# A change to a kernel

A Trainium2 kernel in raw Bass. Each change is traced through the code before it is run; then its result is given, and at the end why.

## The inputs

From the reference program:

~~~python
kernel_name = 'mk_lm_tower_d1_tok_ids1024_r4_fee1c9'
_drawn_inputs = setup_inputs
def setup_inputs(seed: int=0):
    np.random.seed(seed)
    _w = jnp.asarray
    def _rec_inputs():
        import jax
        import jax.numpy as jnp
        _rk = jax.random.key(seed)
        x = jax.random.randint(jax.random.fold_in(_rk, 1), (8, 256), 0, 31993, jnp.int32)
        return x
    x = _rec_inputs()
    def _L0_tok_setup():
        import jax, jax.numpy as jnp
        import numpy as np
        VOCAB_SIZE = 8000
        EMBED_DIM = 256
        def _trunc_normal(key, shape, lo=-3.0, hi=3.0):
            return jax.random.truncated_normal(key, lo, hi, shape, dtype=jnp.float32)
        key = jax.random.key(seed)
        k_x, k_w = jax.random.split(key)
        x = jax.random.randint(k_x, (4, 512), 0, VOCAB_SIZE, dtype=jnp.int64 if jax.config.read('jax_enable_x64') else jnp.int32)
        embeddings = _trunc_normal(k_w, (VOCAB_SIZE, EMBED_DIM))
        return {'x': x, 'embeddings': embeddings}
    _L0_tok_all = _L0_tok_setup()
    _L0_tok_in = {k: v for k, v in _L0_tok_all.items() if k in ('embeddings',)}
    del _L0_tok_all
    def _L0_attn_setup():
        import jax, jax.numpy as jnp
        import numpy as np
        N_HEADS = 16
        def _rotate_half(t):
            shp = t.shape
            t2 = t.reshape(*shp[:-1], shp[-1] // 2, 2)
            return jnp.stack((-t2[..., 1], t2[..., 0]), axis=-1).reshape(shp)
        key = jax.random.key(seed)
        k1, k2, k3 = jax.random.split(key, 3)
        B, N, D = (2, 512, 256)
        x = jax.random.normal(k1, (B, N, D), dtype=jnp.float32)
        w_qkv = jax.random.normal(k2, (D, 3 * D), dtype=jnp.float32) * D ** (-0.5)
        w_proj = jax.random.normal(k3, (D, D), dtype=jnp.float32) * D ** (-0.5)
        return {'x': x, 'w_qkv': w_qkv, 'w_proj': w_proj}
    _L0_attn_all = _L0_attn_setup()
    _L0_attn_in = {k: v for k, v in _L0_attn_all.items() if k in ('w_qkv', 'w_proj')}
    del _L0_attn_all
    def _L0_ffn_setup():
        import jax, jax.numpy as jnp
        import numpy as np
        B, S, H, E = (2, 2048, 256, 8)
        SCALE = 0.5
        key = jax.random.key(seed)
        k1, k2 = jax.random.split(key)
        x = jax.random.normal(k1, (B, S, H), dtype=jnp.float32)
        gate_w = jax.random.normal(k2, (E, H), dtype=jnp.float32) * 0.02
        coeff = SCALE * (1.0 + 0.05 * jnp.arange(E, dtype=jnp.float32))
        expert_w = coeff[:, None, None] * jnp.eye(H, dtype=jnp.float32)
        return {'x': x, 'gate_w': gate_w, 'expert_w': expert_w}
    _L0_ffn_all = _L0_ffn_setup()
    _L0_ffn_in = {k: v for k, v in _L0_ffn_all.items() if k in ('gate_w', 'expert_w')}
    del _L0_ffn_all
    return {'x': x, 'L0_tok_embeddings': _L0_tok_in['embeddings'], 'L0_attn_w_qkv': _L0_attn_in['w_qkv'], 'L0_attn_w_proj': _L0_attn_in['w_proj'], 'L0_ffn_gate_w': _L0_ffn_in['gate_w'], 'L0_ffn_expert_w': _L0_ffn_in['expert_w']}
def setup_inputs(seed=0):
    import zlib
    import numpy as np
    out = dict(_drawn_inputs(seed))
    spreads = {}
    factors = {}
    for name, (base, spread) in spreads.items():
        noise = np.random.default_rng([zlib.crc32(name.encode()), seed]).standard_normal(out[name].shape)
        drawn = base * np.exp(spread * noise) if base else spread * noise
        out[name] = jnp.asarray(drawn.astype(out[name].dtype))
    for name, factor in factors.items():
        out[name] = (out[name] * factor).astype(out[name].dtype)
    return out
~~~

## The kernel

This version passes the check below. Parts that the changes do not touch are left out, as marked.

~~~python
from contextlib import ExitStack
import numpy as np
import concourse.bass as bass
from concourse import mybir
F32 = mybir.dt.float32
F32R = mybir.dt.float32r
I32 = mybir.dt.int32
U32 = mybir.dt.uint32
ALU = mybir.AluOpType
ACT = mybir.ActivationFunctionType
AX = mybir.AxisListType
P = 128
# ... lines 13 to 15 left out
N_EXP = 8
STACKS = 3
VALS = 3
ROUTED = 6
BLOCKS = ROUTED * 2 + N_EXP - 1
PAIRS = (BLOCKS + 1) // 2
REGION = (ROUTED * 2 + 1) * P
NOWHERE = 1 << 30
def rope_tables(n, hd):
# ... lines 25 to 29 left out
    both = np.stack([cos, sin], axis=1).astype(np.float32)
    return np.ascontiguousarray(both.reshape(n // P, P, 2, hd).transpose(1, 0, 2, 3))
def position_tables(n_rows):
# ... lines 33 to 35 left out
    flat = [e, e * REGION - 1, np.arange(ROUTED * 2) * P, (e[None, :] <= e[:, None]).reshape(-1), j,
            (j[:, None] * P + e[None, :] * REGION).reshape(-1), e * n_rows]
    flat = np.concatenate(flat)[None, :].repeat(P, 0)
    return np.ascontiguousarray(np.concatenate([flat, p + 1, p + P * np.arange(ROUTED * 2)[None, :]], 1).astype(np.float32))
def tower(nc, x, emb, w_qkv, w_proj, gate_w, expert_w, rope, ramp, out):
    NB, N, _ = out.shape
    V, D = emb.shape
    HD = rope.shape[3]
    NH = D // HD
    NT = N // P
    C = D // P
    GROUPS = NH // 4
    SCALE = float(HD) ** -0.5
    KS = 3 * HD
    KM = KS + 2
    assert NT == 2 and C == 2 and NH == 16 and HD == 16 and NB % 2 == 0
    with ExitStack() as ctx:
# ... lines 53 to 56 left out
        def sem(name):
            return ctx.enter_context(nc.semaphore(name))
        rope_sb = sb("rope_sb", [P, NT, 2, HD])
        tables = sb("tables", [P, ramp.shape[1]])
        at = np.cumsum([0, N_EXP, N_EXP, ROUTED * NT, N_EXP * N_EXP, BLOCKS, BLOCKS * N_EXP, N_EXP, 1, ROUTED * NT])
        ramp_sb, tab_start, tab_full, tab_lower, tab_block, tab_row, tab_column, tab_next, tab_ids = [
            tables[:, int(a):int(z)] for a, z in zip(at, at[1:])]
# ... lines 64 to 76 left out
        ids = sb("ids", [P, NB * NT], I32)
        h0 = sb("h0", [P, NB * NT, D])
# ... lines 79 to 85 left out
        ROW = 2 * D + 4
        with ExitStack() as late:
            def over(name, shape, dt=F32):
                return late.enter_context(nc.sbuf_tensor(name, shape, dt))
            blank = over("blank", [P, ROW])
            blank_at = over("blank_at", [P, N_EXP], U32)
            n_rows = over("n_rows", [P, N_EXP])
            fuller = over("fuller", [P, N_EXP, ROUTED * NT])
# ... lines 94 to 107 left out
            block_column = over("block_column", [P, BLOCKS], I32)
            result = [over(f"result{i}", [P, 2, D]) for i in range(2)]
            res = over("res", [P, NT, D])
        rope_a = sb("rope_a", [P, NT, 2 * NH, HD])
        rope_b = sb("rope_b", [P, NT, 2 * NH, HD])
        qk = sb("qk", [P, NT, 4, HD, 8])
        parts = sb("parts", [P, 2, 4, N], F32R)
        Q_LOW, Q_HIGH, K_HIGH, K_LOW = range(4)
        with nc.sbuf_tensor("ew_raw", [P, C, N_EXP * D], F32) as ew_raw:
            pass
        late_stacks = sb("late_stacks", [P, 8, 2, N], F32R)
        stacks = [sb(f"stacks{i}", [P, 8, 2, N], F32R) for i in range(2)] + [late_stacks]
        vals = [sb(f"vals{i}", [P, NT, NH, STRIP]) for i in range(VALS)]
        block_high = [stacks[0][:, 2 * i, :, :].rearrange("p j n -> p (j n)") for i in range(2)]
        block_low = [stacks[0][:, 2 * i + 1, :, :].rearrange("p j n -> p (j n)") for i in range(2)]
# ... lines 123 to 130 left out
        o_rs = sb("o_rs", [P, NT, NH])
        o_n = sb("o_n", [P, NT, NH, HD])
# ... lines 133 to 145 left out
        ends = [tab_start] + [sb(f"ends{b}", [P, N_EXP])[:, :] for b in range(ROUTED)]
        row_no = sb("row_no", [P, NT])
        row_at = sb("row_at", [P, ROUTED, NT], U32)
# ... lines 149 to 156 left out
        wide_raw = ew_raw[:, :, :].rearrange("p c n -> p (c n)")
        fetched = [[wide_raw[:, (2 * i + j) * ROW:(2 * i + j + 1) * ROW] for j in range(2)] for i in range(3)]
        sorted_rows = nc.dram_tensor("sorted_rows", [N_EXP * REGION, ROW], F32, kind="Internal").ap()
# ... lines 160 to 169 left out
        ids_in, rope_in, wp_in, ew_in, gw_in = map(sem, "ids_in rope_in wp_in ew_in gw_in".split())
        wqkv_in = [sem(f"wqkv_in{c}") for c in range(C)]
        gathered = [sem(f"gathered{b}") for b in range(NB)]
        h_zero, filled, pool_filled, ident_ok, identr_ok = map(sem, "h_zero filled pool_filled ident_ok identr_ok".split())
        wqkv_h_ok, wqkv_l_ok, wp_h_ok, wp_l_ok = map(sem, "wqkv_h_ok wqkv_l_ok wp_h_ok wp_l_ok".split())
        ew_h_ok, ew_l_ok, gw_h_ok, gw_l_ok = map(sem, "ew_h_ok ew_l_ok gw_h_ok gw_l_ok".split())
        f_stats, f_moments, f_var, f_rstd, f_normed = map(sem, "f_stats f_moments f_var f_rstd f_normed".split())
        xt_ps, xh_ok, xl_ok, v_ps, v_ok, qk_ps = map(sem, "xt_ps xh_ok xl_ok v_ps v_ok qk_ps".split())
        roped, rotated, qkt_ps, qkh_ok, qkl_ok, ones_ok = map(
            sem, "roped rotated qkt_ps qkh_ok qkl_ok ones_ok".split())
        ones_in = sem("ones_in")
        stack_in = sem("stack_in")
        s_ps, max_ok, mh_ok, ml_ok, mt_ps, mt_ok = map(sem, "s_ps max_ok mh_ok ml_ok mt_ps mt_ok".split())
        m_in = [sem("m_in0"), sem("m_in1")]
        t_ps, exp_ok, o_ps, o_ok = map(sem, "t_ps exp_ok o_ps o_ok".split())
        ot_ps, ors_ok, on_ok, ont_ps, oh_ok, ol_ok, proj_ps, h1_ok = map(
            sem, "ot_ps ors_ok on_ok ont_ps oh_ok ol_ok proj_ps h1_ok".split())
        g_stats, g_moments, g_var, g_rstd, g_normed, base_ok = map(
            sem, "g_stats g_moments g_var g_rstd g_normed base_ok".split())
        yt_ps, yh_ok, yl_ok, gate_ps, gate_ok, gatet_ps, score_ok, top_ok, at_ok, mask_ok = map(
            sem, "yt_ps yh_ok yl_ok gate_ps gate_ok gatet_ps score_ok top_ok at_ok mask_ok".split())
        exp_ps, acc_ok, res_ok, out_ok = map(sem, "expert_ps acc_ok res_ok out_ok".split())
# ... lines 192 to 198 stand in the diff
        routed_out = [sem("routed_out0"), sem("routed_out1")]
        SLOTS = 16
        VISITS = 8
        UNITS = 8
        FRONT = dict(stats=-8, norm=-6, x=-5, x_low=-4, qk0=-3, qk1=-1, rotate0=-2, rotate1=0, t0=1, low0=2, t1=3, low1=4, v=5)
        EARLY = dict(stats=-8, norm=-6, x=-5, x_low=-4, qk0=-3, qk1=-2, rotate0=-2, rotate1=-1, t0=0, low0=1, t1=1, low1=2, v=3)
        SECOND = dict(stats=-13, norm=-13, x=-12, x_low=-11, qk0=-10, qk1=-9, rotate0=-9, rotate1=-8, t0=-6, low0=-5, t1=-5,
# ... lines 206 to 211 stand in the diff
            return k < 4
        def front(k, what):
# ... lines 214 to 220 stand in the diff
            return 0 <= b + k < NB
        def steps(step):
            for b in range(-3, NB + 2):
                step(b, b % 2)
        def front_bank(k, t):
            return e_bank if early(k) and t == 1 else f_bank
        def first(b):
            return b == -2
        def second(b):
            return b == -1
        def score_pair(b, v):
            return t_pair if b == 0 and v % 2 else s_pair
        def maxima_slot(b):
            return 9 if b < 3 else 11
        def place(h):
            return 64 * (h % 2), h // 2
        def head(h):
            return 8 * (h % 2) + h // 2
        expert_banks = [e_bank, f_bank] + s_bank
        turn_bank = [f_bank, e_bank]
# ... lines 241 to 249 stand in the diff
        def fetches(m):
            return sum(16 * len(blocks_of(i)) for i in range(m % 3, m + 1, 3))
# ... lines 252 to 261 stand in the diff
            if value > 0:
                engine.wait_ge(semaphore, value)
        block = ctx.enter_context(nc.Block())
        @block.sync
        def _(sp):
            sp.sem_inc(out_ok, 16)
            sp.dma_start(ids[:, :], x).then_inc(ids_in, 16)
            for c in range(C):
                sp.dma_start(wqkv_raw[:, c, :], w_qkv[c * P:(c + 1) * P, :]).then_inc(wqkv_in[c], 16)
            sp.dma_start(rope_sb[:, :, :, :], rope).then_inc(rope_in, 16)
            sp.dma_start(tables[:, :], ramp).then_inc(rope_in, 16)
            sp.dma_start(gw_raw[:, :, :], gate_w).then_inc(gw_in, 16)
# ... lines 274 to 280 stand in the diff
                    r = 64 * half + KS
                    sp.dma_start(stacks[b % STACKS][r:r + 2, 4 * u:4 * u + 4, 0, :].bitcast(F32),
                                 max_rows[8 * half:8 * half + 8, u, :].bitcast(F32)).then_inc(m_in[u], 16)
            def restack(b):
                wait(sp, qkl_ok, b * NT + NT)
# ... lines 286 to 303 stand in the diff
                    sp.wait_ge(routed_out[(m - 3) % 2], sent(m - 3))
                for j in blocks_of(m):
                    row = sp.value_load(block_row[0:1, j:j + 1], min_val=0, max_val=N_EXP * REGION - P)
                    sp.dma_start(fetched[m % 3][j % 2], sorted_rows[bass.ds(row, P), :]).then_inc(block_in[m % 3], 16)
            def store(b):
# ... lines 309 to 319 stand in the diff
                    maximum(b + 1, 0)
# ... lines 321 to 326 stand in the diff
            def ones_rows(i):
# ... lines 328 to 334 stand in the diff
            for m in (PAIRS - 2, PAIRS - 1):
                sp.wait_ge(routed_out[m % 2], sent(m))
        @block.gpsimd
        def _(pool):
            g = nc.gpsimd
            pool.sem_inc(res_ok, 1)
            g.memset(ident[:, :], 0.0).then_inc(pool_filled, 1)
            g.memset(neg_half[:, :], -0.5).then_inc(pool_filled, 1)
            pool.wait_ge(pool_filled, 2)
            g.affine_select(out=ident[:, :], in_=ident[:, :], compare_op=ALU.not_equal, fill=1.0, base=0,
                            pattern=[[-1, P]], channel_multiplier=1).then_inc(ident_ok, 1)
# ... lines 346 to 350 left out
                g.affine_select(out=upper[:, :], in_=upper[:, :], compare_op=ALU.is_ge, fill=0.0, base=0,
                                pattern=[[1, P]], channel_multiplier=-1).then_inc(upper_ok, 1)
            def number_rows(b):
                wait(pool, rows_out[b % 2], 16 * NT * (b // 2))
                g.tensor_scalar(row_ids[b % 2], tab_ids[:, b * NT:(b + 1) * NT].rearrange("p (t o) -> p t o", o=1)
                                .broadcast_to([P, NT, ROW - 2 * D]), 0.0, None, ALU.add).then_inc(row_ids_ok, 1)
            def send_rows(b):
                wait(pool, row_at_ok, b + 1)
                wait(pool, row_ids_ok, b + 1)
                wait(pool, base_ok, b + 1)
                for t in range(NT):
# ... lines 362 to 373 stand in the diff
            def send_results(m):
                wait(pool, block_ok, m + 1)
                for j in blocks_of(m):
                    g.indirect_dma_start(out.rearrange("b n d -> (b n) d"),
                                         bass.IndirectOffsetOnAxis(ap=fetched[m % 3][j % 2][:, 2 * D:2 * D + 1].bitcast(U32), axis=0),
                                         result[m % 2][:, j % 2, :], None, bounds_check=NB * N - 1,
                                         oob_is_err=False).then_inc(routed_out[m % 2], 16)
            def gather(b):
                for j in range(b * NT, (b + 1) * NT):
                    pool.wait_ge(h_zero, b + 1)
                    g.indirect_dma_start(h0[:, j, :], None, emb, bass.IndirectOffsetOnAxis(ap=ids[:, j:j + 1], axis=0),
# ... lines 385 to 406 left out
            def finish(b):
                wait(pool, acc_ok, (b - ROUTED) * 16 + 17)
                wait(pool, out_ok, (b - ROUTED) * 16 + 16)
                g.tensor_tensor(res[:, :, :], acc[:, 0, :, :], acc[:, 1, :, :], ALU.add).then_inc(res_ok, 1)
            def expert_weights(ks):
                for k in ks:
                    pool.wait_ge(ew_h_ok, k + 1)
                    w = slice(k % 4 * 2 * D, (k % 4 + 1) * 2 * D)
                    g.tensor_tensor(ew_l[:, k // 4, w], ew_raw[:, k // 4, w], ew_h[:, k // 4, w].bitcast(F32),
                                    ALU.subtract).then_inc(ew_l_ok, 1)
# ... lines 417 to 420 left out
            def step(b, p):
                for s in range(SLOTS):
                    g_at = SLOTS * b + s
# ... lines 424 to 426 left out
                    for k in batches(front, "stats", g_at):
                        f_rs_of(k)
                    for k in batches(post, "stats", g_at):
                        g_rs_of(k)
                    for k in batches(post, "g_norm", g_at):
                        residuals(k)
                    for k in range(ROUTED):
                        if g_at == place_at(k):
                            number_rows(k)
                            send_rows(k)
                            if k == ROUTED - 1:
                                send_blanks()
# ... lines 439 to 445 stand in the diff
                    if s == 6 and b == -2:
                        gather(2)
                        gather(3)
                    if s == 6 and b in (-1, 0):
                        gather(2 * b + 6)
# ... lines 451 to 458 stand in the diff
            gather(1)
            steps(step)
        @block.tensor
        def _(pe):
            mm = nc.tensor.matmul
            tr = nc.tensor.transpose
            def product(o, xh, xl, wh, wl):
                n = 0
                for c in range(C):
                    for a, w in ((xh, wh), (xl, wh), (xh, wl)):
                        m = mm(o, a(c), w(c), start=(n == 0), stop=(n == 3 * C - 1))
# ... lines 470 to 509 left out
            def scores_wait(b, v, half):
                if v == 0:
                    wait(pe, stack_in, b * 160 + 160)
                done = 2 * v - 2 if b == 0 else b * NH + 2 * v
                wait(pe, max_ok, done - half)
            def scores_tile(b, v, half, t):
                r, pair = place(2 * v + half)
                m = mm(score_pair(b, v)[:, half, t * N:(t + 1) * N], stacks[b % STACKS][r:r + KS, pair, 0, t * P:(t + 1) * P],
                       stacks[b % STACKS][r:r + KS, pair, 1, :], start=True, stop=True)
                if t == NT - 1:
                    m.then_inc(s_ps, 1)
            def max_transpose(b, u):
                wait(pe, o_ok, (b - 1) * GROUPS + (4 if u else 1 if maxima_slot(b) == 9 else 2))
                wait(pe, ml_ok, b * 2 + u + 1)
                for t in range(NT):
                    m = tr(o_bank[0:16, N + t * P:N + (t + 1) * P].bitcast(F32R),
                           max_parts[:, u, t, :, :, :].rearrange("p i a j -> p (i a j)"), ident_r[:, :])
# ... lines 527 to 538 stand in the diff
            def t_scores_tile(b, v, half, c):
                r, pair = place(2 * v + half)
                m = mm(t_pair[:, half, c * N:(c + 1) * N], stacks[b % STACKS][r:r + KM, pair, 1, c * P:(c + 1) * P],
                       stacks[b % STACKS][r:r + KM, pair, 0, :], start=True, stop=True)
                if c == NT - 1:
                    m.then_inc(t_ps, 1)
            def visit(b, v):
                for half in range(2):
                    if here(b, 0):
                        t_scores_wait(b, v, half)
                    if here(b, 1):
# ... lines 550 to 562 left out
            def outputs(b, g):
                wait(pe, exp_ok, b * NH + 4 * g + 4)
# ... lines 565 to 574 left out
            def o_transpose(b, t):
# ... lines 576 to 578 left out
                elif not last(b):
# ... lines 580 to 583 left out
            def on_transpose(b):
                wait(pe, on_ok, b * NT + NT)
                for c in range(C):
                    for t in range(NT):
                        k = (c * NT + t) * P
                        m = tr(m_bank[:, k:k + P],
                               o_n[:, t, c * NH // C:(c + 1) * NH // C, :].rearrange("p h d -> p (h d)"), ident[:, :])
# ... lines 591 to 604 left out
            def gate(b, p):
# ... lines 606 to 618 left out
            def experts(b, p, n):
                banks, k = expert_banks, b - ROUTED
                u, t = n // NT, n % NT
                if k == 0 and n == 0:
                    wait(pe, block_ok, PAIRS)
# ... lines 624 to 628 left out
            def count_places(b):
                p = b % 2
                if b == 0:
                    pe.wait_ge(upper_ok, 1)
                    pe.wait_ge(every_ok, 1)
                    wait(pe, qkl_ok, 4 * NT)
                wait(pe, row_at_ok, b)
                wait(pe, mask_ok, b * NT + NT)
                mm(e_bank[:, 0:N_EXP], upper[:, :], mask[:, p, 0, :], start=True, stop=True)
                mm(e_bank[:, N_EXP:2 * N_EXP], upper[:, :], mask[:, p, 1, :], start=True, stop=False)
                mm(e_bank[:, N_EXP:2 * N_EXP], every[:, :], mask[:, p, 0, :], start=False, stop=True)
# ... lines 640 to 646 stand in the diff
                    wait(pe, v_ok, NB)
                if m == 1:
                    wait(pe, row_at_ok, ROUTED)
                for j in blocks_of(m):
                    for c in range(C):
                        k = (j % 2 * C + c) * P
                        i = tr(turn_bank[m % 2][:, k:k + P], fetched[m % 3][j % 2][:, c * P:(c + 1) * P], ident[:, :])
                i.then_inc(bt_ps, 1)
            def block_products(m):
                if m == 0:
                    pe.wait_ge(ew_l_ok, 8)
                    wait(pe, max_ok, NB * NH)
# ... lines 659 to 665 stand in the diff
                                lambda c: ew_h[:, c, bass.ds(w, D)], lambda c: ew_l[:, c, bass.ds(w, D)])
                i.then_inc(block_ps, 1)
            def step(b, p):
                for s in range(SLOTS):
                    g_at = SLOTS * b + s
                    if s % 2 == 0:
                        visit(b, s // 2)
                    if here(b, 0) and s == 3:
                        max_transpose(b, 1)
                    if here(b, 1) and s == maxima_slot(b + 1):
                        max_transpose(b + 1, 0)
                    for k in batches(post, "o1", g_at):
                        if not last(k):
# ... lines 679 to 681 left out
                    for k in batches(post, "proj", g_at):
                        if last(k):
# ... lines 684 to 686 left out
                    for k in batches(post, "gate", g_at):
                        gate(k, k % 2)
                    for k in batches(post, "gate_t", g_at):
# ... lines 690 to 696 left out
                        for k in batches(front, f"t{t}", g_at):
                            qk_transpose(k, t)
                    for k in batches(front, "v", g_at):
                        project_v(k)
                    if here(b, -1) and s == 1:
                        outputs(b - 1, 3)
                    if here(b, 0) and s in (5, 9, 13):
                        outputs(b, (s - 5) // 4)
                    for k in range(ROUTED):
                        if g_at == place_at(k):
                            count_places(k)
# ... lines 708 to 714 stand in the diff
                    for k in batches(post, "o0", g_at):
                        o_transpose(k, 0)
                        if last(k):
                            o_transpose(k, 1)
                    for k in batches(post, "proj", g_at):
                        if not last(k):
                            out_project(k)
            pe.wait_ge(ident_ok, 1)
            pe.wait_ge(identr_ok, 1)
            pe.wait_ge(filled, VALS)
            steps(step)
        @block.scalar
        def _(act):
# ... lines 728 to 732 left out
            def values(b):
                wait(act, v_ps, b + 1)
                copy(vals[b % VALS][:, :, :, 0:HD], f_bank[:, :].rearrange("p (t h d) -> p t h d", t=NT, h=NH)).then_inc(v_ok, 1)
# ... lines 736 to 743 left out
            def exp(b, v):
                if v % 2 == 0:
                    wait(act, o_ps, b * GROUPS + v // 2 - 1)
                for half in range(2):
                    wait(act, t_ps, b * NH + 2 * v + half + 1)
# ... lines 749 to 761 left out
            def block_top(m):
                n = len(blocks_of(m)) * D
# ... lines 764 to 769 left out
            def expert_weights(k):
                if k == 0:
                    act.wait_ge(ew_in, 16)
                w = slice(k % 4 * 2 * D, (k % 4 + 1) * 2 * D)
                copy(ew_h[:, k // 4, w], ew_raw[:, k // 4, w]).then_inc(ew_h_ok, 1)
            def step(b, p):
                for s in range(SLOTS):
                    g_at = SLOTS * b + s
# ... lines 778 to 789 left out
                    for t in range(NT):
                        for k in batches(front, f"t{t}", g_at):
                            qk_high(k, t)
                    for k in batches(front, "v", g_at):
                        values(k)
                    if here(b, 1) and s == maxima_slot(b + 1):
                        max_row(b + 1, 0)
                    for k in batches(post, "y", g_at):
                        y_high(k, k % 2)
                    for k in batches(post, "gate", g_at):
                        gate_row(k)
# ... lines 801 to 808 stand in the diff
                        act.wait_ge(gw_in, 16)
                        copy(gw_parts[:, :, 0, :], gw_raw[:, :, :]).then_inc(gw_h_ok, 1)
            for c in range(C):
                act.wait_ge(wqkv_in[c], 16)
                copy(wqkv_h[:, c, :], wqkv_raw[:, c, :]).then_inc(wqkv_h_ok, 1)
            act.wait_ge(filled, VALS)
            steps(step)
        @block.vector
        def _(dve):
            v = nc.vector
            def norm_stats(b, src, st, mv, stats, moments):
                for t in range(NT):
                    v.bn_stats(st[:, t, :], src(t)).then_inc(stats, 1)
                for t in range(NT):
                    wait(dve, stats, b * NT + t + 1)
# ... lines 824 to 837 left out
            def rotate(b, t):
# ... lines 839 to 841 left out
                src = front_bank(b, t)[:, :].rearrange("p (h d) -> p h d", d=HD)
                cos = rope_sb[:, t, 0:1, :].broadcast_to([P, 2 * NH, HD])
                v.tensor_tensor(rope_a[:, t, :, :], src, cos, ALU.mult).then_inc(roped, 1)
                swap = front_bank(b, t)[:, :].rearrange("p (h i two) -> p h i two", two=2, i=HD // 2)[:, :, :, ::-1]
                sin = rope_sb[:, t, 1:2, :].broadcast_to([P, 2 * NH, HD]).rearrange("p h (i two) -> p h i two", two=2)
# ... lines 847 to 854 left out
            def maximum(b, k):
                for half in (1, 0):
                    wait(dve, s_ps, b * NH + 2 * k + 2 - half)
# ... lines 858 to 860 left out
            def max_split(b, u):
                wait(dve, max_ok, b * NH + 8 * u + 8)
# ... lines 863 to 867 left out
            def o_norm(b, t):
                wait(dve, ot_ps, b * NT + t + 1)
                o = strips_bank(b, t)[:, :].rearrange("p (h s) -> p h s", s=STRIP)
                v.reciprocal(o_rs[:, t, :], o[:, :, HD]).then_inc(ors_ok, 1)
                wait(dve, ors_ok, b * NT + t + 1)
                v.tensor_tensor(o_n[:, t, :, :], o[:, :, 0:HD],
                                o_rs[:, t, :].rearrange("p (h o) -> p h o", o=1).broadcast_to([P, NH, HD]),
                                ALU.mult).then_inc(on_ok, 1)
            def o_low(b):
# ... lines 877 to 880 left out
            def residual(b):
# ... lines 882 to 896 left out
            def y_low(b, p):
# ... lines 898 to 901 left out
            def choose(b, p):
                wait(dve, gatet_ps, b + 1)
                both = m_bank[:, N:N + NT * 2 * N_EXP].rearrange("p (t a e) -> p t e a", t=NT, a=2)
                v.tensor_reduce(score[:, :, :], both, AX.X, ALU.add).then_inc(score_ok, 1)
# ... lines 906 to 929 left out
            def plan_blocks():
# ... lines 931 to 935 left out
                wait(dve, ends_ok, ROUTED)
                v.tensor_scalar(blank_at[:, :], ends[ROUTED], tab_next, None, ALU.add).then_inc(blank_at_ok, 1)
                v.tensor_tensor(n_rows[:, :], ends[ROUTED], tab_start, ALU.subtract).then_inc(plan_ok, 1)
                dve.wait_ge(plan_ok, 1)
                v.tensor_tensor(fuller[:, :, :], per_expert(n_rows[:, :], ROUTED * NT),
                                tab_full.rearrange("p (o k) -> p o k", o=1).broadcast_to([P, N_EXP, ROUTED * NT]),
                                ALU.is_gt).then_inc(plan_ok, 1)
                dve.wait_ge(plan_ok, 2)
                v.tensor_reduce(n_blocks[:, :], fuller[:, :, :], AX.X, ALU.add).then_inc(plan_ok, 1)
                dve.wait_ge(plan_ok, 3)
                v.tensor_tensor(lower[:, :, :], tab_lower.rearrange("p (a e) -> p a e", e=N_EXP),
                                n_blocks[:, :].rearrange("p (o e) -> p o e", o=1).broadcast_to([P, N_EXP, N_EXP]),
                                ALU.mult).then_inc(plan_ok, 1)
                dve.wait_ge(plan_ok, 4)
                v.tensor_reduce(block_end[:, :], lower[:, :, :], AX.X, ALU.add).then_inc(plan_ok, 1)
                dve.wait_ge(plan_ok, 5)
                v.tensor_tensor(block_start[:, :], block_end[:, :], n_blocks[:, :], ALU.subtract).then_inc(plan_ok, 1)
                v.tensor_tensor(ended[:, :, :], per_block(block_end[:, :]), block_no, ALU.is_le).then_inc(plan_ok, 1)
                dve.wait_ge(plan_ok, 6)
                v.tensor_tensor(begun[:, :, :], per_block(block_start[:, :]), block_no, ALU.is_le).then_inc(plan_ok, 1)
                v.tensor_scalar(shift[:, :], block_start[:, :], -float(P), n_rows[:, 0:1], ALU.mult, ALU.subtract).then_inc(plan_ok, 1)
                dve.wait_ge(plan_ok, 8)
                v.tensor_tensor(owner[:, :, :], begun[:, :, :], ended[:, :, :], ALU.subtract).then_inc(plan_ok, 1)
                dve.wait_ge(plan_ok, 9)
                v.tensor_tensor(first_row[:, :, :], tab_row.rearrange("p (j e) -> p j e", e=N_EXP), per_block(shift[:, :]),
                                ALU.add).then_inc(plan_ok, 1)
                dve.wait_ge(plan_ok, 11)
                v.tensor_tensor(owned_row[:, :, :], first_row[:, :, :], owner[:, :, :], ALU.mult).then_inc(plan_ok, 1)
                v.tensor_tensor(owned_column[:, :, :], owner[:, :, :], per_block(tab_column), ALU.mult).then_inc(plan_ok, 1)
                dve.wait_ge(plan_ok, 12)
                v.tensor_reduce(row_sum[:, :], owned_row[:, :, :], AX.X, ALU.add).then_inc(plan_ok, 1)
                dve.wait_ge(plan_ok, 14)
                v.tensor_scalar(block_row[:, :], row_sum[:, :], n_rows[:, 0:1], None, ALU.add).then_inc(plan_ok, 1)
                v.tensor_reduce(column_sum[:, :], owned_column[:, :, :], AX.X, ALU.add).then_inc(plan_ok, 1)
                dve.wait_ge(plan_ok, 16)
                v.tensor_copy(block_column[:, :], column_sum[:, :]).then_inc(plan_ok, 1)
            def block_rest(m):
                n = len(blocks_of(m)) * D
# ... lines 974 to 977 left out
            def block_result(m):
                n = len(blocks_of(m))
# ... lines 980 to 982 left out
                both = wide_raw[:, 2 * (m % 3) * ROW:2 * (m % 3 + 1) * ROW].rearrange("p (j r) -> p j r", j=2)
                v.tensor_tensor(result[m % 2][:, 0:n, :], s_bank[m % 2][:, 0:n * D].rearrange("p (j d) -> p j d", d=D),
                                both[:, 0:n, D:2 * D], ALU.add).then_inc(block_ok, 1)
            def select(b, p, n):
                banks, k = expert_banks, b - ROUTED
# ... lines 988 to 1010 left out
            def proj_weights_low():
                dve.wait_ge(wp_h_ok, 1)
                weights_low(wp_l[:, :, :], wp_raw, wp_h[:, :, :], wp_l_ok)
            def step(b, p):
                for s in range(SLOTS):
                    g_at = SLOTS * b + s
                    if here(b, 1) and s % 2:
                        maximum(b + 1, s // 2)
                        if s == 7:
                            max_split(b + 1, 0)
# ... lines 1021 to 1027 stand in the diff
                    if here(b, -2) and not routed(b - 2) and s > 0 and unit_in(b, s - 1) is not None:
                        select(b - 2, p, unit_in(b, s - 1))
                    for k in batches(front, "stats", g_at):
                        f_norm_a(k)
                        if k == 0:
                            qkv_weights_low()
                    for k in batches(front, "norm", g_at):
                        f_norm_b(k)
                    for k in batches(front, "x_low", g_at):
                        x_low(k)
                    if b == -2 and s == 5:
                        proj_weights_low()
                    for t in range(NT):
                        for k in batches(front, f"rotate{t}", g_at):
                            rotate(k, t)
                    for t in range(NT):
                        for k in batches(front, f"low{t}", g_at):
                            qk_low(k, t)
                    for t in range(NT):
                        for k in batches(post, f"norm{t}", g_at):
                            o_norm(k, t)
                    for k in batches(post, "o_low", g_at):
# ... lines 1050 to 1056 stand in the diff
                    for k in batches(post, "choose", g_at):
                        choose(k, k % 2)
                    for k in range(ROUTED):
                        if g_at == place_at(k):
                            find_rows(k)
                            if k == ROUTED - 1:
                                plan_blocks()
# ... lines 1064 to 1070 stand in the diff
                v.memset(h0[:, b * NT:(b + 1) * NT, :], 0.0).then_inc(h_zero, 1)
            v.memset(ones[:, :], 1.0).then_inc(ones_ok, 1)
            dve.wait_ge(ident_ok, 1)
            v.tensor_copy(ident_r[:, :], ident[:, :]).then_inc(identr_ok, 1)
            for i in range(VALS):
                v.memset(vals[i][:, :, :, HD:STRIP], 0.0).then_inc(h_zero, 1)
            dve.wait_ge(h_zero, NB + VALS)
            for i in range(VALS):
                v.memset(vals[i][:, :, :, HD:HD + 1], 1.0).then_inc(filled, 1)
            steps(step)
def kernel(x, L0_tok_embeddings, L0_attn_w_qkv, L0_attn_w_proj, L0_ffn_gate_w, L0_ffn_expert_w):
# ... lines 1082 to 1087 left out
    arrays = {
# ... lines 1089 to 1093 left out
        "expert_w": rows(np.asarray(L0_ffn_expert_w).transpose(2, 0, 1).reshape(d, -1)),
# ... lines 1095 to 1104 left out
~~~

## The check

Each version is built for the chip and then run in the instruction-level simulator with its race detector on. The run must end, and the outputs must be finite and agree with the reference within bounds. A version can fail by a data race, a semaphore race, a deadlock, NaN or inf, wrong values, a read of memory that it has not written, or a refusal by the build. The simulator fills memory that was never written with NaN and refuses most reads of bytes that still belong to an earlier tile.

## Change 1, to the kernel above

~~~diff
--- before.py
+++ after.py
@@ -192,7 +192,8 @@
         upper_ok, every_ok, blank_ok, row_ids_ok = map(sem, "upper_ok every_ok blank_ok row_ids_ok".split())
         place_ps, place_ok, placed_ok, ends_ok, row_no_ok, row_at_ok = map(
             sem, "place_ps place_ok placed_ok ends_ok row_no_ok row_at_ok".split())
-        blank_at_ok, plan_ok, blanks_out = map(sem, "blank_at_ok plan_ok blanks_out".split())
+        blank_at_ok, plan_ok, blanks_out, more_blanks_out = map(
+            sem, "blank_at_ok plan_ok blanks_out more_blanks_out".split())
         rows_out = [sem("rows_out0"), sem("rows_out1")]
         block_in = [sem(f"block_in{i}") for i in range(3)]
         bt_ps, bh_ok, bl_ok, block_ps, block_ok = map(sem, "bt_ps bh_ok bl_ok block_ps block_ok".split())
@@ -206,6 +207,7 @@
                       low1=-4, v=-3)
         POST = dict(o0=2, o1=4, norm0=3, norm1=5, on=6, o_low=7, proj=8, residual=9, stats=10, g_norm=11,
                     y=12, y_low=13, gate=14, gate_t=15, choose=15)
+        QUICK = dict(POST, o_low=6, proj=7, residual=8, stats=8, g_norm=9, y=10, y_low=10, gate=11, gate_t=12, choose=12)
         LAST = dict(o0=2, o1=2, norm0=3, norm1=3, on=4, o_low=5, proj=6, residual=7, stats=7, g_norm=8,
                     y=9, y_low=10, gate=11, gate_t=12, choose=12)
         def early(k):
@@ -214,7 +216,7 @@
             table = SECOND if k == 1 else EARLY if early(k) else FRONT
             return SLOTS * (k - 2) + table[what]
         def post(k, what):
-            return SLOTS * (k + 1) + (LAST if last(k) else POST)[what]
+            return SLOTS * (k + 1) + (LAST if last(k) else QUICK if k == ROUTED - 1 else POST)[what]
         def batches(when, what, g):
             return [k for k in range(NB) if when(k, what) == g]
         def here(b, k):
@@ -241,9 +243,12 @@
         def routed(b):
             return b < ROUTED
         def place_at(b):
-            return SLOTS * (b + 2) + 2
+            return SLOTS * (b + 1) + 13 if b == ROUTED - 1 else SLOTS * (b + 2) + 2
+        TURNS = (5, 7, 9, 11, 13, 15, 16, 17, 18, 19, 20)
         def turn_at(m):
-            return SLOTS * (NB - 1) + 11 + m
+            return SLOTS * (NB - 1) + TURNS[m]
+        def product_at(m):
+            return turn_at(m + 1)
         PLAN = 17
         def blocks_of(m):
             return range(2 * m, min(2 * m + 2, BLOCKS))
@@ -252,10 +257,12 @@
         def sent(m):
             return sum(16 * len(blocks_of(i)) for i in range(m % 2, m + 1, 2))
         def unit_in(b, s):
-            slots = tuple(range(6, 14)) if b == NB else tuple(range(0, NH, 2))
+            slots = tuple(range(4, 12)) if b == NB else tuple(range(0, NH, 2))
             return slots.index(s) if s in slots else None
         def last(b):
             return b == NB - 1
+        def tight(b):
+            return b in (ROUTED - 1, NB - 1)
         def strips_bank(b, t):
             return t_bank[0] if last(b) and t == 1 else m_bank
         def wait(engine, semaphore, value):
@@ -274,7 +281,6 @@
             for b in range(2):
                 sp.wait_ge(gathered[b], 16 * NT)
             sp.dma_start(wp_raw, w_proj.rearrange("(c p) n -> p c n", p=P)).then_inc(wp_in, 16)
-            sp.dma_start(ew_raw[:, :, :], expert_w).then_inc(ew_in, 16)
             def maximum(b, u):
                 wait(sp, mt_ok, b * 2 + u + 1)
                 for half in range(2):
@@ -286,18 +292,25 @@
                 wait(sp, t_ps, (b - STACKS) * NH + NH)
                 for half in range(2):
                     r = 64 * half
-                    both = stacks[b % STACKS][r:r + HD, :, :, :].bitcast(F32)
+                    both = stacks[b % STACKS][r:r + KS:3, :, :, :].bitcast(F32)
                     sp.dma_start(both.rearrange("d j k n -> d j (k n)"),
                                  parts[:, half, Q_HIGH:K_HIGH + 1, :].bitcast(F32)).then_inc(stack_in, 16)
                     for i, (q_part, k_part) in enumerate(((Q_LOW, K_HIGH), (Q_HIGH, K_LOW))):
                         for k, part in enumerate((q_part, k_part)):
-                            at = r + (i + 1) * HD
-                            sp.dma_start(stacks[b % STACKS][at:at + HD, :, k, :].bitcast(F32),
+                            sp.dma_start(stacks[b % STACKS][r + i + 1:r + KS:3, :, k, :].bitcast(F32),
                                          parts[:, half, part, :].bitcast(F32)).then_inc(stack_in, 16)
+            def send_blanks():
+                sp.wait_ge(blank_ok, 2)
+                sp.wait_ge(blank_at_ok, 1)
+                for e in range(N_EXP // 2, N_EXP):
+                    row = sp.value_load(blank_at[0:1, e:e + 1], min_val=0, max_val=N_EXP * REGION - P)
+                    sp.dma_start(sorted_rows[bass.ds(row, P), :], blank[:, :]).then_inc(more_blanks_out, 16)
             def fetch(m):
                 if m == 0:
                     sp.wait_ge(plan_ok, PLAN)
-                    sp.wait_ge(blanks_out, 16 * N_EXP)
+                    sp.wait_ge(ew_l_ok, 8)
+                    sp.wait_ge(blanks_out, 16 * N_EXP // 2)
+                    sp.wait_ge(more_blanks_out, 16 * N_EXP // 2)
                     for i in range(2):
                         sp.wait_ge(rows_out[i], 16 * NT * ROUTED // 2)
                 if m >= 3:
@@ -309,11 +322,11 @@
                 wait(sp, res_ok, b - ROUTED + 2)
                 sp.dma_start(out[b].rearrange("(t p) d -> p t d", p=P), res[:, :, :]).then_inc(out_ok, 16)
             def step(b, p):
+                if b == NB - 2:
+                    wait(sp, t_ps, b * NH)
+                    sp.dma_start(ew_raw[:, :, :], expert_w).then_inc(ew_in, 16)
                 if here(b, 0):
                     maximum(b, 1)
-                if b == 0:
-                    sp.wait_ge(ew_l_ok, 8)
-                    ones_rows(2)
                 if here(b, 2):
                     restack(b + 2)
                 if here(b, 1):
@@ -321,6 +334,8 @@
                 if b == NB - 1:
                     for m in range(PAIRS):
                         fetch(m)
+                if b == NB - 2:
+                    send_blanks()
                 if here(b, -2) and not routed(b - 2):
                     store(b - 2)
             sp.wait_ge(ones_ok, 1)
@@ -328,7 +343,7 @@
                 for half in range(2):
                     r = 64 * half + KS
                     sp.dma_start(stacks[i][r:r + 2, :, 1, :].bitcast(F32), ones[:, :]).then_inc(ones_in, 16)
-            for i in range(2):
+            for i in range(STACKS):
                 ones_rows(i)
             steps(step)
             sp.wait_ge(out_ok, 16 * (NB - ROUTED + 1))
@@ -362,12 +377,13 @@
                     g.indirect_dma_start(sorted_rows, bass.IndirectOffsetOnAxis(ap=row_at[:, b, t:t + 1], axis=0),
                                          rows[b % 2][:, t, :], None, bounds_check=N_EXP * REGION - 1,
                                          oob_is_err=False).then_inc(rows_out[b % 2], 16)
-            def send_blanks():
+            def make_blank():
                 g.memset(blank[:, 0:2 * D], 0.0).then_inc(blank_ok, 1)
                 g.memset(blank[:, 2 * D:ROW].bitcast(I32), NOWHERE).then_inc(blank_ok, 1)
+            def send_blanks():
                 pool.wait_ge(blank_ok, 2)
                 pool.wait_ge(blank_at_ok, 1)
-                for e in range(N_EXP):
+                for e in range(N_EXP // 2):
                     g.indirect_dma_start(sorted_rows, bass.IndirectOffsetOnAxis(ap=blank_at[:, e:e + 1], axis=0),
                                          blank[:, :], None, bounds_check=N_EXP * REGION - 1,
                                          oob_is_err=False).then_inc(blanks_out, 16)
@@ -439,7 +455,7 @@
                     if s == 0 and here(b, -3) and not routed(b - 3):
                         finish(b - 3)
                     for m in range(PAIRS):
-                        if g_at == turn_at(m) + 1:
+                        if g_at == product_at(m):
                             send_results(m)
                     if s == 8 and b == -1:
                         upper_triangle()
@@ -451,8 +467,10 @@
                         gather(2 * b + 7)
                     if s == 6 and b == -1:
                         gate_weights()
-                    if s % 2 and b == -1:
-                        expert_weights([s // 2])
+                    if b == NB - 2 and 6 <= s < 14:
+                        expert_weights([s - 6])
+                    if b == NB - 2 and s == 0:
+                        make_blank()
                 if b == NB + 1:
                     finish(b - 2)
             gather(0)
@@ -527,12 +545,10 @@
                 m.then_inc(mt_ps, 1)
             def t_scores_wait(b, v, half):
                 if v == 0 and b == 0:
-                    pe.wait_ge(ones_in, 64)
+                    pe.wait_ge(ones_in, 96)
                     pe.wait_ge(wp_l_ok, 1)
                     pe.wait_ge(gw_l_ok, 1)
                     pe.wait_ge(max_ok, NH)
-                if v == 0 and b == 2:
-                    pe.wait_ge(ones_in, 96)
                 if v % 4 == 0:
                     wait(pe, m_in[v // 4], b * 32 + 32)
                 wait(pe, exp_ok, b * NH + 2 * v + half - 1)
@@ -640,7 +656,12 @@
                 for t in range(NT):
                     m = mm(e_bank[:, 2 * N_EXP:3 * N_EXP], every[:, :], mask[:, p, t, :], start=(t == 0), stop=(t == NT - 1))
                 m.then_inc(place_ps, 1)
+            columns = {}
             def turn_blocks(m):
+                if m == 0:
+                    pe.wait_ge(plan_ok, PLAN)
+                for j in blocks_of(m):
+                    columns[j] = pe.value_load(block_column[0:1, j:j + 1], min_val=0, max_val=(N_EXP - 1) * D)
                 wait(pe, block_in[m % 3], fetches(m))
                 wait(pe, bl_ok, m - 1)
                 if m == 0:
@@ -659,7 +680,7 @@
                 wait(pe, bl_ok, m + 1)
                 wait(pe, block_ok, m - 1)
                 for j in blocks_of(m):
-                    w = pe.value_load(block_column[0:1, j:j + 1], min_val=0, max_val=(N_EXP - 1) * D)
+                    w = columns.pop(j)
                     i = product(s_bank[m % 2][:, j % 2 * D:(j % 2 + 1) * D],
                                 lambda c: block_high[m % 2][:, (j % 2 * C + c) * P:(j % 2 * C + c + 1) * P],
                                 lambda c: block_low[m % 2][:, (j % 2 * C + c) * P:(j % 2 * C + c + 1) * P],
@@ -708,7 +729,8 @@
                     for m in range(PAIRS):
                         if g_at == turn_at(m):
                             turn_blocks(m)
-                        if g_at == turn_at(m) + 1:
+                    for m in range(PAIRS):
+                        if g_at == product_at(m):
                             block_products(m)
                     if here(b, -2) and not routed(b - 2) and unit_in(b, s) is not None:
                         experts(b - 2, p, unit_in(b, s))
@@ -801,8 +823,8 @@
                     for m in range(PAIRS):
                         if g_at == turn_at(m):
                             block_top(m)
-                    if second(b) and s % 2:
-                        expert_weights(s // 2)
+                    if b == NB - 2 and 6 <= s < 14:
+                        expert_weights(s - 6)
                     if first(b) and s == 4:
                         act.wait_ge(wp_in, 16)
                         copy(wp_h[:, :, :], wp_raw).then_inc(wp_h_ok, 1)
@@ -1021,7 +1043,7 @@
                     if here(b, 0) and s == 0:
                         max_split(b, 1)
                     for k in batches(post, "stats", g_at):
-                        if not last(k):
+                        if not tight(k):
                             g_norm_a(k)
                     for k in batches(post, "g_norm", g_at):
                         g_norm_b(k)
@@ -1050,7 +1072,7 @@
                         o_low(k)
                     for k in batches(post, "residual", g_at):
                         residual(k)
-                        if last(k):
+                        if tight(k):
                             g_norm_a(k)
                     for k in batches(post, "y_low", g_at):
                         y_low(k, k % 2)
@@ -1064,7 +1086,7 @@
                     for m in range(PAIRS):
                         if g_at == turn_at(m):
                             block_rest(m)
-                        if g_at == turn_at(m) + 1:
+                        if g_at == product_at(m):
                             block_result(m)
             dve.sem_inc(acc_ok, 1)
             for b in range(NB):
~~~

### Trace

1. Hunks in order.
   - New semaphore `more_blanks_out`.
   - Table `QUICK`; `post` uses it for batch 5; `place_at(5)` moves; `TURNS` and `product_at` set the block slots; `unit_in(8, s)` uses slots 4..11; `tight`.
   - SP: the `ew_raw` load moves to step 6; `restack` interleaves partitions with step 3; new SP `send_blanks`; new `fetch(0)` waits; `ones_rows(2)` moves to the start.
   - Pool: `make_blank` at b=6, s=0; `send_blanks` sends 4 experts; `send_results` at `product_at`; `expert_weights` at b=6, s=6..13.
   - PE: `ones_in` 96 at b=0; column registers loaded in `turn_blocks`; turn now precedes product in a slot.
   - ACT: `expert_weights` at b=6. DVE: `tight` for `g_norm_a`, `block_result` at `product_at`.

2. Sizes: NB=8, NT=2, ROUTED=6, BLOCKS=19, PAIRS=10, ROW=516, REGION=1664. `TURNS` has 11 entries, so `product_at(9)` is `TURNS[10]`=20, in range. Turns are slots 117,119,121,123,125,127,128..131; products 119..132.

3. `restack`: with KS=48, `r:r+KS:3` gives rows 0,3..45; `r+1::3` gives 1..46; `r+2::3` gives 2..47. Each has 16 rows, disjoint. Row 3d holds (Q_HIGH, K_HIGH), 3d+1 (Q_LOW, K_HIGH), 3d+2 (Q_HIGH, K_LOW). Both operands of `scores_tile` use the same permutation of the contraction, so the sum is the same. Rows 48 and 49 still hold maxima and ones. Is a partition step of 3 legal for a DMA? The step is in dim 0; the Trainium skill's DMA page says that the DGE takes the partition from dim 0 only and mis-addresses later dims that step partitions; here `j` and `(k n)` stay inside the row. The DMA count is 5 per half, 160 per batch, as `stack_in` expects. Compute reads stay contiguous.

4. Does loading `ew_raw` late hurt `late_stacks`? Each is 16384 B at the same place. `stacks[2]` serves batches 2 and 5. SP waits `t_ps` for 6*16=96, all transposed scores of batch 5; the plain scores of 5 came in step 4. Matmuls complete in program order, so every read is over. The writes of batch 5 were awaited by `stack_in` and `m_in`. `restack(8)` does not exist. `ones_rows(2)` at the start now finds no `ew_raw` data there, and 3*32=96 is awaited in full at b=0. Closed.

5. The `ew` readers: ACT waits `ew_in` 16 at slot 102, Pool waits `ew_h_ok` k+1, k=0..7 once each. Could the wait cycle? SP reaches the load after step 5 work; `t_ps` 96 needs only PE step 5. Then `maximum(6, 1)` follows, needed by PE at s=8. No cycle. `fetch(0)` overwrites `ew_raw` through `fetched`, and waits `ew_l_ok` 8, which covers both readers. `block_products(0)` waits it too.

6. `make_blank` at slot 96: `blank` (2064 B) lies over the start of `rope_a` (4096 B). Who last touches `rope_a`? `rotate(7, 1)` at FRONT: 80+0=80 on DVE writes it last, and Pool's `rotated_sum(7, 1)` in slot 80 reads it after that. Does Pool know that both ended? At slot 82 Pool ran `send_rows(3)`, with `wait(pool, row_at_ok, b + 1)` = 4, raised by DVE's `find_rows(3)` at slot 82, after slot 80. DVE is a strict FIFO. That closes DVE's writes, and `wait(pool, row_ids_ok, b + 1)` in `send_rows(3)`, on the increment of Pool's later `number_rows(3)`, closes Pool's own read, without the old position at slot 114.

7. Planning at slot 109 instead of 114: the late tables lie over `rope_a`, `rope_b` and, for `result`, `qk`. DVE's own rope writes are at slot 80, and so is Pool's last read of them, `rotated_sum(7, 1)`; DVE is ordered after both by `qk_low(7, 1)` at slot 84, whose wait for `qkh_ok` 16 follows PE's wait for `rotated` 16; PE reads `qk` by 83, before the scores that `block_products(0)` waits for with `max_ok` 128. `res` may reach into `parts`, whose DMA reads ended before PE's scores of 7. Closed.

8. SP blanks: `blank_at` is `ends + tab_next`, tab_next = p+1. Partition 0 gives ends+1, and P rows from there equal the per-partition rows ends+p+1. The largest is 7*1664+1536=13184=8*1664-128, equal to `max_val`. Each half counts 4*16=64=`16 * N_EXP // 2`. SP waits `blank_ok` 2 and `blank_at_ok` 1. The blank rows follow each expert's rows, so they overlap neither `send_rows` nor the other half.
   - Could the wait lock SP? It comes after `maximum(7, 0)` in step 6 and before `maximum(7, 1)`. DVE reaches 109 with only step 6 work, which needs `m_in` of 6 already sent. No cycle.

9. QUICK for batch 5: base 96. o0 98, norm0 99, o1 100, norm1 101, on and o_low 102, proj 103, residual and stats 104, g_norm 105, y and y_low 106, gate 107, gate_t and choose 108, place 109. Residual at 104 needs `proj_ps` from PE 103. DVE's `g_norm_a(5)` moves after `residual(5)` by `tight`; the plain branch skips 5, so once only. Pool's rstd at 104, DVE `g_norm_b` at 105. `y_low` shares slot 106 with the PE transposes; PE's slot 106 visit needs maxima from s=9 only. Batch 4 ends at 95, `place_at(4)`=98 precedes 109. The lines for `find_rows`, `y` and `gate` banks are left out.

10. `number_rows(5)` waits `rows_out[1]` 64: batches 1 and 3. `send_rows(5)` waits `row_at_ok` 6 and `base_ok` 6, at slot 109 after 105. Good.

11. Block pipeline, slot 119: PE runs `turn_blocks(1)` then `block_products(0)`. Turn 1 waits `bl_ok` 0 and `row_at_ok` 6 (e_bank free of place counts). Products 0 wait `bl_ok` 1, given by `block_rest(0)` at 117. DVE's loop meets `block_result(0)` before `block_rest(1)`; the result needs `block_ps` 1, and PE does not need rest 1 for it.
   - Middle, slot 127: turn 5 waits `block_in[2]` for fetch 5, which waits results of 2, sent at `product_at(2)`=123. `bl_ok` 4 covers the previous use of e_bank.
   - `block_high[1]` for turn 5 was last read by products 3 at slot 125, before turn 5 on PE. `s_bank` reuse waits `block_ok` m-1.
   - Last: products 9 at 132 precede `experts(6)` unit 0 in the same slot, which waits `block_ok` 10; DVE's `block_result(9)` is at 132 and its first `select` at 133. No cycle.

12. First turn at 117: f_bank after `v_ok` 8. `block_high` lies over `stacks[0]`, last read by batch 6 in step 6, before `bt_ps`. `s_bank` is idle in step 7. Fetch 0 comes after SP's `maximum(7, 1)`, fed by `max_transpose(7, 1)` at slot 115, before 117; ACT's own slot for that row is left out.

13. Column registers: `plan_ok` 17 is awaited at m=0. Increments counted in `plan_blocks`: 17, the last being `block_column`. At turn m+1 at most four values are live, of which products m pops the two of pair m. Each j is loaded and popped once.

14. `choose(6)` 127 precedes `experts(6)` 132; `choose(7)` 140 precedes 144. Units at 132..139 are consumed at 133..140.

15. No fault survived. The riskiest access is the early memset of `blank` over `rope_a`, closed by `wait(pool, row_at_ok, b + 1)` and `wait(pool, row_ids_ok, b + 1)` in `send_rows(3)`; next is the late `ew_raw` load, closed by `wait(sp, t_ps, b * NH)`. Some risk remains in waits left out around the earlier batch 5 phases. The forecast is a pass.

Verdict before the run: it passes the check (chance of passing: 82 in 100).

### Result

The version passed the check. It also gave the right result on a Trainium2 chip.

## Why change 1 passed

A near version failed with a semaphore race:

~~~text
SemaphoreRace: PE (I-1088) waits for semaphore $145 ones_in >= 64, which can be met by SP (I-63) (incremented it to 16), SP (I-64) (incremented it to 32), SP (I-65) (incremented it to 48), SP (I-66) (incremented it to 64) and also by SP (I-65) (incremented it to 48), SP (I-66) (incremented it to 64), SP (I-67) (incremented it to 80), SP (I-68) (incremented it to 96): on hardware the wait may pass after either.
~~~

From that version to this one (the hunks that bear on the fault; 2 others are left out):

~~~diff
--- before.py
+++ after.py
@@ -193,5 +193,6 @@
         place_ps, place_ok, placed_ok, ends_ok, row_no_ok, row_at_ok = map(
             sem, "place_ps place_ok placed_ok ends_ok row_no_ok row_at_ok".split())
-        blank_at_ok, plan_ok, blanks_out = map(sem, "blank_at_ok plan_ok blanks_out".split())
+        blank_at_ok, plan_ok, blanks_out, more_blanks_out = map(
+            sem, "blank_at_ok plan_ok blanks_out more_blanks_out".split())
         rows_out = [sem("rows_out0"), sem("rows_out1")]
         block_in = [sem(f"block_in{i}") for i in range(3)]
@@ -304,9 +305,11 @@
                 for e in range(N_EXP // 2, N_EXP):
                     row = sp.value_load(blank_at[0:1, e:e + 1], min_val=0, max_val=N_EXP * REGION - P)
-                    sp.dma_start(sorted_rows[bass.ds(row, P), :], blank[:, :]).then_inc(blanks_out, 16)
+                    sp.dma_start(sorted_rows[bass.ds(row, P), :], blank[:, :]).then_inc(more_blanks_out, 16)
             def fetch(m):
                 if m == 0:
                     sp.wait_ge(plan_ok, PLAN)
-                    sp.wait_ge(blanks_out, 16 * N_EXP)
+                    sp.wait_ge(ew_l_ok, 8)
+                    sp.wait_ge(blanks_out, 16 * N_EXP // 2)
+                    sp.wait_ge(more_blanks_out, 16 * N_EXP // 2)
                     for i in range(2):
                         sp.wait_ge(rows_out[i], 16 * NT * ROUTED // 2)
@@ -543,10 +546,8 @@
             def t_scores_wait(b, v, half):
                 if v == 0 and b == 0:
-                    pe.wait_ge(ones_in, 64)
+                    pe.wait_ge(ones_in, 96)
                     pe.wait_ge(wp_l_ok, 1)
                     pe.wait_ge(gw_l_ok, 1)
                     pe.wait_ge(max_ok, NH)
-                if v == 0 and b == 2:
-                    pe.wait_ge(ones_in, 96)
                 if v % 4 == 0:
                     wait(pe, m_in[v // 4], b * 32 + 32)
~~~

The easiest place to break was the wait on `ones_in`. `ones_rows(2)` moved to the start of SP, so `for i in range(STACKS): ones_rows(i)` issues six DMAs of 16 back to back, 96 in all. In the near version PE still waited for 64 at b=0 and for 96 only at b=2. Its message says that the 64 could be met by SP (I-63) to (I-66) and also by a set with (I-67) and (I-68). The Trainium skill's DMA page gives the ground: DMAs in flight that share a semaphore finish independently, so a partial count does not tell which data landed. A pass at 64 could leave a ones row of `stacks[0]` or `stacks[1]` unwritten.

Here `pe.wait_ge(ones_in, 96)` stands before the first transposed scores. 96 is the full sum, so only all six meet it. In the kernel before the change, `ones_rows(2)` came in step 0 after `maximum(0, 1)`, whose `wait(sp, mt_ok, b * 2 + u + 1)` follows PE's `max_transpose(0, 1)` at s=3. PE had by then passed its wait for 64 at v=0, so the last two DMAs could not help to meet it. The wait on `ew_l_ok` between them guards the bytes of `ew_raw` and does not order PE's wait.

The blanks keep the same rule: Pool's half counts on `blanks_out`, SP's on `more_blanks_out`, each awaited in full at 64. The near version's shared `blanks_out` was also awaited at its full sum, 128, so this rule alone does not ask for the split. The near version's shared count drew no message in the run shown; a fault there is not run.

The trace in hindsight. The forecast was right. Step 4 decided it: six DMAs, "3*32=96 is awaited in full at b=0", which is what the near version failed to do. Step 8 recounted each half of the blanks as 64 but did not say why there are two semaphores.

Step 7 uses "the scores that `block_products(0)` waits for with `max_ok` 128" for `result` over `qk`, and that holds: `block_result(0)` writes `result` only after those products. The wait comes after planning at slot 109, so it does not guard the planning tables; for those the step rests on DVE's wait for `qkh_ok` 16 at slot 84. The value 128 itself is NB * NH = 8 * 16.

Steps 7, 9 and 12 rested partly on left-out lines (`qk` copies, `find_rows`, the row of maxima on ACT). The pass shows that the simulator found no fault there in the order it ran.

To carry over. When DMAs that share a semaphore are moved so that more of them are in flight together, check that each wait on it counts every increment that is ordered neither after the wait nor after the increments it counts, since a smaller count can be met by the wrong ones.
